# A change to a kernel

A Trainium2 kernel in raw Bass. Each change is traced through the code before it is run; then its result is given, and at the end why.

## The inputs

The reference program's inputs, by name, type and shape:

~~~text
x: float32 [8, 100, 2048]
ctx_4096: float32 [8, 722, 2048]
g_xattn: float32 [1]
g_ffn: float32 [1]
L0_ffn_qweight: int32 [2048, 1536]
L0_ffn_weight_scale: float32 [2048, 1]
L0_ffn_weight_zero_point: float32 [2048, 1]
L0_ffn_bias: float32 [2048]
~~~

## The kernel

This version passes the check below. Parts that the changes do not touch are left out, as marked.

~~~python
from contextlib import ExitStack
import concourse.bass as bass
from concourse import mybir
F32 = mybir.dt.float32
F32R = mybir.dt.float32r
F16 = mybir.dt.float16
I32 = mybir.dt.int32
U16 = mybir.dt.uint16
ALU = mybir.AluOpType
ACT = mybir.ActivationFunctionType
AX = mybir.AxisListType
EPS = 1e-5
X_SCALE = 256.0
BIAS16 = 1024 + 32
def flamingo_block(nc, x, ctx_in, g_xattn, g_ffn, qweight, wscale, wzero, wbias, out):
    B, R, D = x.shape
    K = ctx_in.shape[1]
    N, WP = qweight.shape
    P = 128
    CH = D // P
    GW = K // 2
    assert K % 2 == 0 and GW <= 512 and R <= P
    ROWS = [P, P, GW - 2 * P] * 2
    FIRST = [0, P, 2 * P, GW, GW + P, GW + 2 * P]
    NT = len(ROWS)
    NCH = D // 512
    G4 = D // 4
    LAST = B - 1
    RING = 5
    HALVED = 5
    PAIRS = 3
    ORDER = [0, 1, 2, 5, 3, 4]
    LAST_ORDER = [0, 1, 5, 3, 2, 4]
    AHEAD = 3
    MW = GW + GW % 2
    NB = N // 512
    MT = -(-B * R // P)
    MROWS = [min(P, B * R - m * P) for m in range(MT)]
    RT = 4
    EARLY = (LAST * R) // P
    TAIL = MROWS[-1]
    STRIPS = P // 32
    assert TAIL <= 32 and CH % STRIPS == 0 and EARLY == MT - 2
    with ExitStack() as stack:
        def sb(name, shape, dt=F32):
            return stack.enter_context(nc.sbuf_tensor(name, shape, dt))
        def psum(name, shape):
            return stack.enter_context(nc.psum_tensor(name, shape, F32))
        def sem(name):
            return stack.enter_context(nc.semaphore(name))
        x1_dram = nc.dram_tensor("x1_scratch", (B, R, D), F32, kind="Internal").ap()
        rows_dram = nc.dram_tensor("rows_scratch", (B * R, D), F32, kind="Internal").ap()
        rs_dram = nc.dram_tensor("rs_scratch", (B * R, 1), F32, kind="Internal").ap()
        x1_rows = x1_dram.rearrange("b r d -> (b r) d")
        out_rows = out.rearrange("b r n -> (b r) n")
        raw = sb("raw", [P, 2, NT, D])
        xT_tail = sb("xT_tail", [P, 2, CH, 32], F16)
        with ExitStack() as attention:
            qT = attention.enter_context(nc.sbuf_tensor("qT", [P, 2, CH, R], F32R))
            khi, klo = (attention.enter_context(nc.sbuf_tensor(name, [P, RING, MW], F32R)) for name in ("khi", "klo"))
        consts = sb("consts", [P, 3, D])
        sb("consts_rest", [P, 736])
        assert 3 * D + 736 >= 2 * CH * R + 2 * RING * MW + 32
        xa = sb("xa", [P, D])
        xres = [sb(f"xres{k}", [P, D]) for k in range(2)]
        E = sb("E", [P, 2, GW])
        ph = sb("ph", [P, 2, HALVED, R], F32R)
        pT = sb("pT", [P, R])
        ident = sb("ident", [P, P])
        ident16 = sb("ident16", [P, P], F16)
        fold = sb("fold", [P, 32])
        fold_r = sb("fold_r", [P, 32], F32R)
        stats = sb("stats", [P, 2, NCH, 6])
        mr = sb("mr", [P, 2, 2])
        ln = sb("ln", [P, 2, 4])
        half = sb("half", [P, 1])
        soft = sb("soft", [P, 2, 4])
        shift = sb("shift", [P, 2])
        rsum = sb("rsum", [P, 2])
        rneg = sb("rneg", [P, 2])
        rs_all = sb("rs_all", [P, MT])
        gates = sb("gates", [P, 2])
        scale = sb("scale", [P, 2])
        tg = sb("tg", [P, 3])
        with ExitStack() as attention:
            vhi, vlo = (attention.enter_context(nc.sbuf_tensor(name, [P, PAIRS, D], F32R)) for name in ("vhi", "vlo"))
        with ExitStack() as ahead:
            parts_hi, parts_lo = (ahead.enter_context(nc.sbuf_tensor(name, [P, 512], F32R)) for name in ("parts_hi", "parts_lo"))
        late = sb("late", [P, 2 * PAIRS, D])
        def region(par, t, n=1):
            return raw[:, par, t:t + n, :].rearrange("p t d -> p (t d)")
        wraw = [region(0, 2 * k)[:, 0:WP].bitcast(I32) for k in range(2)]
        unp = [region(0, 1)[:, k * 1024:(k + 1) * 1024].bitcast(U16).rearrange("p (j g) -> p j g", j=4) for k in range(2)]
        WT = [region(0, 4, 2).bitcast(F16).rearrange("p (c n) -> p c n", c=CH),
              region(1, 3, 2).bitcast(F16).rearrange("p (c n) -> p c n", c=CH)]
        wn = [xa[:, k * 1024:(k + 1) * 1024].bitcast(F16) for k in range(2)]
        scB, bB, cB = (consts[:, k, :] for k in range(3))
        xrow = [xa[:, :], region(1, 2), late[:, 2, :]]
        XROW = [(0, 0), (0, 1), (1, 0), (0, 2), (2, 0), (1, 1), (0, 3)]
        xT = [b.bitcast(F16).rearrange("p (h c r) -> p h c r", h=2, c=CH)
              for b in (region(0, 3), region(1, 0), region(1, 1), late[:, 4, :], region(1, 5), xres[LAST % 2][:, :])] + [xT_tail]
        x1t = [late[:, 3, k * 512:(k + 1) * 512] for k in range(4)]
        ot = [late[:, 5, k * 512:(k + 1) * 512] for k in range(4)]
        S = psum("S", [P, 2, 512])
        S0 = psum("S0", [P, 2, 512])
        pv = [psum(f"pv{n}", [P, 512]) for n in range(2)] + [S0[:, n, :] for n in range(2)]
        T = [psum(f"T{k}", [P, 512]) for k in range(2)] + pv[0:2]
        ACC = [S[:, 0, :], S[:, 1, :]] + [b[:, :] for b in pv[0:2]] + pv[2:]
        NA = len(ACC)
        s_raw = [[sem(f"s_raw{p}{t}") for t in range(NT)] for p in range(2)]
        s_first = [[[sem(f"s_first{b}{g}{c}") for c in range(NCH)] for g in range(2)] for b in range(2)]
        s_xa0 = [sem(f"s_xa0{c}") for c in range(NCH)]
        s_xa = sem("s_xa")
        s_xres = [sem(f"s_xres{k}") for k in range(2)]
        s_gate = sem("s_gate")
        s_x1out = [sem(f"s_x1out{k}") for k in range(2)]
        s_rsout = sem("s_rsout")
        s_rsin = [sem(f"s_rsin{k}") for k in range(2)]
        s_w = [sem(f"s_w{k}") for k in range(2)]
        s_rowsout = sem("s_rowsout")
        s_xrow = [sem(f"s_xrow{k}") for k in range(3)]
        s_scB, s_bB, s_cB = sem("s_scB"), sem("s_bB"), sem("s_cB")
        s_x1t = [sem(f"s_x1t{k}") for k in range(4)]
        s_out = [sem(f"s_out{k}") for k in range(4)]
        s_id0 = sem("s_id0")
        s_id = sem("s_id")
        s_half = sem("s_half")
# ... lines 128 to 148 left out
        s_q = sem("s_q")
        s_shift = sem("s_shift")
        s_phi = sem("s_phi")
        s_vhi = sem("s_vhi")
        s_vlo = sem("s_vlo")
        s_vused = sem("s_vused")
        s_rows = sem("s_rows")
        s_rs = sem("s_rs")
# ... lines 157 to 175 left out
        FILL = {}
        fills = [0] * len(T)
        def fill(kind, i, n, first=0):
            for f in range(first, first + n):
                k = f % 4 if kind == "S" or kind == "q" and i < 2 else f % 2
                FILL[kind, i, f] = k, fills[k]
                fills[k] += 1
# ... lines 183 to 207 left out
        fill("W", RT + 3, 2)
        def bank(kind, i, f):
            return FILL[kind, i, f]
        def w_tiles_after(nb, m):
            if m == 4 and nb + 2 < NB:
                return [(nb + 2) * RT]
            if m < RT - 1 and 1 <= nb < NB - 1:
                return [(nb + 1) * RT + m + 1]
            return []
        def tile(j):
            nb, p = divmod(j, MT)
            return nb, p if nb < NB - 1 or p < MT - 2 else 2 * MT - 3 - p
        def batches_for(m):
            return -(-min(B * R, (m + 1) * P) // R)
        def halved(b):
            return HALVED if b < LAST else PAIRS
        def lo_made(eng, b, t):
            eng.wait_ge(s_vlo, b * HALVED + t + 1)
        def x1_stored(eng, n):
            for k in range(2):
                eng.wait_ge(s_x1out[k], 16 * len(range(k, n, 2)))
        block = stack.enter_context(nc.Block())
        @block.sync
        def _(sp):
            def load_ctx(b, t):
                sp.dma_start(raw[0:ROWS[t], b % 2, t, :], ctx_in[b, FIRST[t]:FIRST[t] + ROWS[t], :]).then_inc(s_raw[b % 2][t], 16)
            def used(b, t):
                if t < halved(b):
                    lo_made(sp, b, t)
                    if b == 0:
                        sp.wait_ge(s_scores, 1)
                else:
                    sp.wait_ge(s_pvt, b + 1)
            def next_x(b):
                k, u = bank("q", b - 1, 3)
                sp.wait_ge(s_turned[k], u + 1)
                sp.dma_start(xa[0:R, :], x[b]).then_inc(s_xa, 16)
            def next_xres(i):
                if i >= 2:
                    sp.wait_ge(s_rowsout, 16 * (i - 1))
                sp.dma_start(xres[i % 2][0:R, :], x[i]).then_inc(s_xres[i % 2], 16)
            def x1_out(i):
                sp.wait_ge(s_x1, i * NCH + NCH)
                sp.dma_start(x1_dram[i], xres[i % 2][0:R, :]).then_inc(s_x1out[i % 2], 16)
            def rows_out(i):
                sp.wait_ge(s_rows, i + 1)
                src = xres[i % 2 if i < LAST else 1 - i % 2]
                sp.dma_start(rows_dram[i * R:(i + 1) * R, :], src[0:R, :]).then_inc(s_rowsout, 16)
            def piece(c):
                return slice(c * 512, (c + 1) * 512)
            for c in (0, 2):
                sp.dma_start(xa[0:R, piece(c)], x[0, :, piece(c)]).then_inc(s_xa0[c], 16)
            def context_pieces(b):
                for g in range(2):
                    for c in range(NCH):
                        for t in range(3 * g, 3 * g + 3):
                            sp.dma_start(raw[0:ROWS[t], b, t, piece(c)],
                                         ctx_in[b, FIRST[t]:FIRST[t] + ROWS[t], piece(c)]).then_inc(s_first[b][g][c], 16)
            context_pieces(0)
            next_x(1)
# ... lines 268 to 286 left out
            def load_w(n):
                if n >= 2:
                    sp.wait_ge(s_u, n - 1)
                sp.dma_start(wraw[n % 2], qweight[n * P:(n + 1) * P, :]).then_inc(s_w[n % 2], 16)
            def load_rows(m):
                if m == 0:
                    k, u = bank("q", LAST, 3)
                    sp.wait_ge(s_turned[k], u + 1)
                elif m == 4:
                    sp.wait_ge(s_pv, B * NCH)
                elif XROW[m][1]:
                    k, u = bank("x", XROW.index((XROW[m][0], XROW[m][1] - 1)), 3)
                    sp.wait_ge(s_turned[k], u + 1)
                sp.wait_ge(s_rowsout, 16 * batches_for(m))
                k, u = XROW[m]
                sp.dma_start(xrow[k][0:MROWS[m], :], rows_dram[m * P:m * P + MROWS[m], :]).then_inc(s_xrow[k], 16)
            def load_x1(j):
                nb, m = tile(j)
                r = MROWS[m]
                if j == 0:
                    x1_stored(sp, LAST)
                if nb == 0 and m == EARLY:
                    x1_stored(sp, B)
                if j >= 4:
                    sp.wait_ge(s_o, j - 3)
                sp.dma_start(x1t[j % 4][0:r, :], x1_rows[m * P:m * P + r, nb * 512:(nb + 1) * 512]).then_inc(s_x1t[j % 4], 16)
# ... lines 313 to 332 left out
            load_w(RT)
            rows_out(LAST - 1)
            load_rows(3)
            load_w(RT + 1)
            load_rows(4)
            load_w(RT + 2)
            x1_out(LAST)
            for j in range(2):
                load_x1(j)
            sp.wait_ge(s_rsout, 16 * LAST)
            sp.dma_start(rs_all[:, 0:EARLY], rs_dram[0:EARLY * P, :].rearrange("(m p) o -> p (m o)", p=P),
                         allow_slow_non_contiguous=True).then_inc(s_rsin[0], 16)
            rows_out(LAST)
            for j in range(2, 4):
                load_x1(j)
            load_w(RT + 3)
            load_rows(5)
            load_rows(6)
            sp.wait_ge(s_rsout, 16 * B)
            for k in range(EARLY, MT):
                sp.dma_start(rs_all[0:MROWS[k], k:k + 1], rs_dram[k * P:k * P + MROWS[k], :],
                             allow_slow_non_contiguous=True).then_inc(s_rsin[1], 16)
            for j in range(NB * MT - 1):
                    nb, m = tile(j)
                    r = MROWS[m]
                    sp.wait_ge(s_o, j + 1)
                    sp.dma_start(out_rows[m * P:m * P + r, nb * 512:(nb + 1) * 512], ot[j % 4][0:r, :]).then_inc(s_out[j % 4], 16)
                    if j + 4 < NB * MT:
                        load_x1(j + 4)
                    if nb == 0 and m in (1, 3):
                        load_w(2 * RT + m // 2)
                    for n in w_tiles_after(nb, m):
# ... lines 365 to 368 left out
            for h in range(2):
                sp.wait_ge(s_o, j + 1 + h)
                sp.dma_start(out_rows[m * P:m * P + MROWS[m], nb * 512 + 256 * h:nb * 512 + 256 * h + 256],
                             ot[j % 4][0:MROWS[m], 256 * h:256 * h + 256]).then_inc(s_last, 16)
            for k in range(4):
                sp.wait_ge(s_out[k], 16 * len(range(k, NB * MT - 1, 4)))
            sp.wait_ge(s_last, 32)
        @block.gpsimd
        def _(pool):
# ... lines 378 to 391 left out
            def rstd(k, b):
                q = done[0]
                done[0] += 1
                vt, y0, a, c = (ln[0:R, k, i:i + 1] for i in range(4))
                to = X_SCALE if k else 1.0
                dst = mr[0:R, k, 1:2] if k or b >= 2 else scale[0:R, b:b + 1]
                pool.wait_ge(s_aggr[k], b + 1)
                pool.tensor_scalar(vt, mr[0:R, k, 1:2], EPS, None, ALU.add).then_inc(s_var, 1)
                pool.wait_ge(s_var, q + 1)
                pool.tensor_tensor(y0, vt, half[0:R, :], ALU.pow).then_inc(s_pow, 1)
                pool.wait_ge(s_pow, q + 1)
                pool.tensor_tensor(a, y0, y0, ALU.mult).then_inc(s_nt, 1)
                pool.wait_ge(s_nt, q * 4 + 1)
                pool.tensor_tensor(a, a, vt, ALU.mult).then_inc(s_nt, 1)
                pool.wait_ge(s_nt, q * 4 + 2)
                pool.tensor_scalar(c, a, -0.5 * to, 1.5 * to, ALU.mult, ALU.add).then_inc(s_nt, 1)
                pool.wait_ge(s_nt, q * 4 + 3)
                pool.tensor_tensor(dst, y0, c, ALU.mult).then_inc(s_nt, 1)
                pool.wait_ge(s_nt, q * 4 + 4)
                pool.tensor_tensor(a, mr[0:R, k, 0:1], dst, ALU.mult).then_inc(s_shift, 1)
                pool.wait_ge(s_shift, q + 1)
                pool.tensor_scalar(shift[0:R, k:k + 1], a, -1.0, None, ALU.mult).then_inc(s_rstd[k], 1)
            def context_lo(b, t):
                r = ROWS[t]
                pool.wait_ge(s_vhi, b * HALVED + t + 1)
                k = (b * HALVED + t) % PAIRS
                pool.tensor_tensor(vlo[0:r, k, :], raw[0:r, b % 2, t, :], vhi[0:r, k, :].bitcast(F32),
                                   ALU.subtract).then_inc(s_vlo, 1)
            def rs_out(i):
                pool.wait_ge(s_rows, i + 1)
                if i >= 2:
                    pool.wait_ge(s_rsout, 16 * (i - 1))
                pool.tensor_scalar(rneg[0:R, i % 2:i % 2 + 1], rsum[0:R, i % 2:i % 2 + 1], -1.0, None, ALU.mult).then_inc(s_rs, 1)
                pool.wait_ge(s_rs, i + 1)
                if i >= 1:
                    pool.wait_ge(s_rsout, 16 * i)
                pool.dma_start(rs_dram[i * R:(i + 1) * R, :], rneg[0:R, i % 2:i % 2 + 1]).then_inc(s_rsout, 16)
            rstd(0, 0)
            rstd(0, 1)
            pool.wait_ge(s_q, NCH + 1)
            for t in range(PAIRS):
                context_lo(0, t)
            for i in range(B):
                if i + 2 < B:
                    rstd(0, i + 2)
                if i == LAST - 1:
                    rstd(1, i - 1)
                for t in range(PAIRS, halved(i)):
                    context_lo(i, t)
                if i >= 1 and i != LAST - 1:
                    rstd(1, i - 1)
                if i < LAST:
                    for t in range(PAIRS):
                        context_lo(i + 1, t)
                if i >= 1:
                    rs_out(i - 1)
            rstd(1, LAST)
            rs_out(LAST)
        @block.scalar
        def _(act):
            def copied(kind, i, f, dst, src, **how):
                k, u = bank(kind, i, f)
                act.wait_ge(s_turned[k], u + 1)
                act.activation(dst, src(T[k]), ACT.Copy, **how).then_inc(s_free[k], 1)
            def queries(b, fills=range(4)):
                for f in fills:
                    k, u = bank("q", b, f)
                    act.wait_ge(s_turned[k], u + 1)
                    act.activation(qT[:, 0, 4 * f:4 * f + 4, :], T[k][:, 0:4 * R].rearrange("p (c r) -> p c r", r=R),
                                   ACT.Copy).then_inc(s_qhi, 1)
            def keys_hi(b, between):
                for f in range(2 * CH):
                    if f in between:
                        between[f]()
                    k, u = bank("S", b, f)
                    act.wait_ge(s_turned[k], u + 1)
                    act.activation(khi[:, (b * 2 * CH + f) % RING, 0:GW], T[k][:, 0:GW], ACT.Copy).then_inc(s_khi, 1)
            def context_hi(b, t):
                n = b * HALVED + t
                if n >= PAIRS:
                    was, tile = divmod(n - PAIRS, HALVED)
                    if tile == ORDER[-1]:
                        act.wait_ge(s_pv, was * NCH + NCH)
                    else:
                        act.wait_ge(s_vused, was * (HALVED - 1) + tile + 1)
                act.activation(vhi[0:ROWS[t], n % PAIRS, :], raw[0:ROWS[t], b % 2, t, :], ACT.Copy).then_inc(s_vhi, 1)
            def ln1_norm(b):
                act.wait_ge(s_rstd[0], b + 1)
                act.activation(xa[0:R, :], xa[0:R, :], ACT.Identity, bias=shift[0:R, 0:1], scale=mr[0:R, 0, 1:2]).then_inc(s_q, 1)
            def ln2_norm(b):
                act.wait_ge(s_rstd[1], b + 1)
                if b < LAST:
                    act.wait_ge(s_x1out[b % 2], 16 * (b // 2) + 16)
                else:
                    act.wait_ge(s_rowsout, 16 * LAST)
                if b >= 2:
                    act.wait_ge(s_rs, b - 1)
                dst = xres[b % 2 if b < LAST else 1 - b % 2]
                act.activation(dst[0:R, :], xres[b % 2][0:R, :], ACT.Identity, bias=shift[0:R, 1:2], scale=mr[0:R, 1, 1:2],
                               accum_out=rsum[0:R, b % 2:b % 2 + 1]).then_inc(s_rows, 1)
            def exps(b):
                if b >= 1:
                    k, u = bank("P", b - 1, 1)
                    act.wait_ge(s_turned[k], u + 1)
                act.wait_ge(s_nmax, b + 1)
                act.activation(E[0:R, :, :], (S if b else S0)[0:R, :, 0:GW], ACT.Exp, bias=soft[0:R, b % 2, 0:1],
                               scale=scale[0:R, b:b + 1] if b < 2 else 1.0, accum_out=soft[0:R, b % 2, 1:2]).then_inc(s_exp, 1)
            def probs(b):
                k, u = bank("P", b, 0)
                act.wait_ge(s_turned[k], u + 1)
                act.activation(ph[:, 0, 0:2, :], T[k][:, 0:2 * R].rearrange("p (t r) -> p t r", r=R), ACT.Copy)
                act.activation(ph[0:ROWS[2], 0, 2, :], T[k][0:ROWS[2], 2 * R:3 * R], ACT.Copy).then_inc(s_phi, 1)
                k, u = bank("P", b, 1)
                act.wait_ge(s_turned[k], u + 1)
                if b >= 1:
                    act.wait_ge(s_pv, b * NCH)
                src = T[k][:, 0:2 * R].rearrange("p (t r) -> p t r", r=R)
                if b < LAST:
                    act.activation(pT[0:ROWS[5], :], T[k][0:ROWS[5], 2 * R:3 * R], ACT.Copy)
                    act.activation(ph[:, 0, 3:5, :], src, ACT.Copy).then_inc(s_phi, 1)
                else:
                    act.activation(E[:, :, 0:R], src, ACT.Copy).then_inc(s_phi, 1)
            def rows_hi(m, half):
                if m == 5:
                    x1_stored(act, B)
                r = MROWS[m]
                for f in (2 * half, 2 * half + 1):
                    k, u = bank("x", m, f)
                    act.wait_ge(s_turned[k], u + 1)
                    act.activation(xT[m][:, 0, 4 * f:4 * f + 4, :], T[k][:, :].rearrange("p (c r) -> p c r", r=r),
                                   ACT.Copy).then_inc(s_hi, 1)
            def tail_hi():
                k, u = bank("x", MT - 1, 0)
                act.wait_ge(s_turned[k], u + 1)
                act.activation(xT[MT - 1][:, 0, :, :], T[k][:, :].rearrange("p (c r) -> p c r", r=TAIL), ACT.Copy).then_inc(s_hi, 1)
            def weights(n):
                nb, rt = divmod(n, RT)
                for f in range(2):
                    copied("W", n, f, WT[nb % 2][:, 8 * f:8 * f + 8, rt * P:(rt + 1) * P],
                           lambda t: t[:, :].bitcast(F16).rearrange("p (c n) -> p c n", n=P), bias=-float(BIAS16))
            def weights_exact(n):
                if n >= 2 * RT + 2:
                    act.wait_ge(s_wt[(n - 2) % RT], 16 * ((n - 2) // RT - 1))
                act.wait_ge(s_u, n + 1)
                act.activation(wn[n % 2], unp[n % 2].rearrange("p j g -> p (j g)").bitcast(F16), ACT.Copy,
                               bias=-float(BIAS16)).then_inc(s_wn, 1)
            def weights_turned(n):
                nb, rt = divmod(n, RT)
                act.wait_ge(s_y, (nb - 1) * MT)
                act.wait_ge(s_wn, n - 2 * RT + 1)
                act.dma_start_transpose(WT[nb % 2][:, :, rt * P:(rt + 1) * P], wn[n % 2]).then_inc(s_wt[rt], 16)
            def strips(nb):
                if nb == 0:
                    act.wait_ge(s_fold, 1 + STRIPS)
                    act.activation(fold_r[:, :], fold[:, :], ACT.Copy).then_inc(s_fold_r, 1)
                else:
                    act.wait_ge(s_y, nb * MT)
                act.wait_ge(s_strips, nb + 1)
                j = nb * MT + MT - 1 - (nb == NB - 1)
                act.activation(parts_hi[:, :], ACC[j % NA][:, :], ACT.Copy).then_inc(s_parts_hi, 1)
            for c in (1, 3):
                act.dma_start(xa[0:R, c * 512:(c + 1) * 512], x[0, :, c * 512:(c + 1) * 512]).then_inc(s_xa0[c], 16)
            queries(0)
            keys_hi(0, {17: lambda: context_hi(0, 0), 22: lambda: context_hi(0, 1), 27: lambda: context_hi(0, 2)})
            queries(1)
            act.dma_start(xa[0:R, :], x[2]).then_inc(s_xa, 16)
            def first_exps():
                exps(0)
                act.wait_ge(s_gate, 32)
                act.activation(tg[:, 0:2], gates[:, :], ACT.Tanh).then_inc(s_tanh, 1)
            for i in range(LAST):
                between = {}
                if i == 0:
                    between[7] = first_exps
                if i >= 1:
# ... lines 567 to 621 left out
        def _(dve):
            def stats_piece(k, b, src, c):
                dve.bn_stats(stats[0:R, k, c, :], src[0:R, c * 512:(c + 1) * 512]).then_inc(s_stat[k], 1)
            def mean_and_variance(k, b):
                dve.wait_ge(s_stat[k], b * NCH + NCH)
                if k == 0 and b in (1, 2):
                    dve.wait_ge(s_rstd[0], b)
                if b >= 1:
                    dve.wait_ge(s_rows if k else s_q, b if k else NCH + b - 1)
                dve.bn_aggr(mr[0:R, k, :], stats[0:R, k, :, :].rearrange("p a b -> p (a b)")).then_inc(s_aggr[k], 1)
            def ln1_stats(b, c):
                if b == 0:
                    dve.wait_ge(s_xa0[c], 16)
                elif c == 0:
                    dve.wait_ge(s_xa, 16 * b)
                stats_piece(0, b, xa, c)
                if c == NCH - 1:
                    mean_and_variance(0, b)
            def centred(b):
                dve.wait_ge(s_aggr[0], b + 1)
                for p in [xa[0:R, c * 512:(c + 1) * 512] for c in range(NCH)] if b == 0 else [xa[0:R, :]]:
                    dve.tensor_scalar(p, p, mr[0:R, 0, 0:1], None, ALU.subtract).then_inc(s_q, 1)
            def row_max(b):
                dve.wait_ge(s_scores, b + 1)
                nmax = soft[0:R, b % 2, 0:1]
                scores = S if b else S0
                if b >= 2:
                    dve.tensor_reduce(nmax, scores[0:R, :, 0:GW], AX.XY, ALU.max, negate=True).then_inc(s_nmax, 1)
                else:
                    dve.tensor_reduce(nmax, scores[0:R, :, 0:GW], AX.XY, ALU.max, negate=True).then_inc(s_max, 1)
                    dve.wait_ge(s_max, b + 1)
                    dve.wait_ge(s_rstd[0], b + 1)
                    dve.tensor_scalar(nmax, nmax, scale[0:R, b:b + 1], None, ALU.mult).then_inc(s_nmax, 1)
            def coef(b):
                dve.wait_ge(s_exp, b + 1)
                dve.reciprocal(soft[0:R, b % 2, 2:3], soft[0:R, b % 2, 1:2]).then_inc(s_rcp, 1)
                if b == 0:
                    dve.wait_ge(s_tanh, 1)
                dve.wait_ge(s_rcp, b + 1)
                dve.tensor_scalar(soft[0:R, b % 2, 3:4], soft[0:R, b % 2, 2:3], tg[0:R, 0:1], None, ALU.mult).then_inc(s_coef, 1)
            def residual(i):
                dve.wait_ge(s_xres[i % 2], 16 * (i // 2) + 16)
                dve.wait_ge(s_coef, i + 1)
                for n in range(NCH):
                    dve.wait_ge(s_pv, i * NCH + n + 1)
                    piece = xres[i % 2][0:R, n * 512:(n + 1) * 512]
                    dve.scalar_tensor_tensor(out=piece, in0=pv[n][0:R, :], scalar=soft[0:R, i % 2, 3:4], in1=piece,
                                             op0=ALU.mult, op1=ALU.add).then_inc(s_x1, 1)
            def ln2_stats(i):
                dve.wait_ge(s_x1, i * NCH + NCH)
                for c in range(NCH):
                    stats_piece(1, i, xres[i % 2], c)
                mean_and_variance(1, i)
            def probs_lo(b):
# ... lines 676 to 683 left out
                if b == LAST:
                    dve.tensor_copy(pT[0:ROWS[5], :], T[k][0:ROWS[5], 2 * R:3 * R]).then_inc(s_free[k], 1)
                    return
                dve.tensor_tensor(ph[:, 1, 3:5, :], T[k][:, 0:2 * R].rearrange("p (t r) -> p t r", r=R),
                                  ph[:, 0, 3:5, :].bitcast(F32), ALU.subtract).then_inc(s_free[k], 1)
            def rows_lo(m, half):
                r = MROWS[m]
                for f in (2 * half, 2 * half + 1):
                    k, u = bank("x", m, f)
                    dve.wait_ge(s_hi, 4 * m + f + 1)
                    hi, lo = (xT[m][:, h, 4 * f:4 * f + 4, :] for h in range(2))
                    dve.tensor_tensor(lo, T[k][:, :].rearrange("p (c r) -> p c r", r=r), hi, ALU.subtract).then_inc(s_free[k], 1)
            def tail_lo():
                k, u = bank("x", MT - 1, 0)
                dve.wait_ge(s_hi, 4 * (MT - 1) + 1)
                hi, lo = (xT[MT - 1][:, h, :, :] for h in range(2))
                dve.tensor_tensor(lo, T[k][:, :].rearrange("p (c r) -> p c r", r=TAIL), hi, ALU.subtract).then_inc(s_free[k], 1)
# ... lines 701 to 720 left out
            def unpack(n):
                for k in range(5):
                    unpack_piece(n, k)
            def scale_and_bias():
                dve.wait_ge(s_scB, 16)
                dve.tensor_scalar(scB, scB, tg[:, 2:3], None, ALU.mult).then_inc(s_k, 1)
                dve.wait_ge(s_bB, 16)
                dve.tensor_scalar(bB, bB, tg[:, 1:2], None, ALU.mult).then_inc(s_consts, 1)
            def shares():
                dve.wait_ge(s_cB, 16)
                dve.wait_ge(s_k, 1)
                dve.scalar_tensor_tensor(out=cB, in0=cB, scalar=32.0, in1=scB, op0=ALU.subtract, op1=ALU.mult).then_inc(s_consts, 1)
            def before(j):
                nb, m = tile(j)
                r, cols, t = MROWS[m], slice(nb * 512, (nb + 1) * 512), x1t[j % 4]
                if j == 0:
                    dve.wait_ge(s_consts, 2)
                    dve.wait_ge(s_rsin[0], 16)
                if nb == 0 and m == EARLY:
                    dve.wait_ge(s_rsin[1], 16 * (MT - EARLY))
                dve.wait_ge(s_x1t[j % 4], 16 * (j // 4) + 16)
                dve.scalar_tensor_tensor(out=t[0:r, :], in0=cB[0:r, cols], scalar=rs_all[0:r, m:m + 1], in1=t[0:r, :],
                                         op0=ALU.mult, op1=ALU.add).then_inc(s_e1, 1)
                dve.wait_ge(s_e1, j + 1)
                dve.tensor_tensor(t[0:r, :], t[0:r, :], bB[0:r, cols], ALU.add).then_inc(s_e2, 1)
            def after(j):
                nb, m = tile(j)
                r, o = MROWS[m], ot[j % 4]
                if j >= 4:
                    dve.wait_ge(s_out[j % 4], 16 * (j // 4))
                halves = 2 if j == NB * MT - 1 else 1
                w = 512 // halves
                for h in range(halves):
                    part, cols = slice(h * w, (h + 1) * w), slice(nb * 512 + h * w, nb * 512 + (h + 1) * w)
                    dve.wait_ge(s_y, j + 1 + h)
                    dve.tensor_tensor(o[0:r, part], ACC[(j + h) % NA][0:r, part], scB[0:r, cols], ALU.mult).then_inc(s_mul, 1)
                    dve.wait_ge(s_mul, j + 1 + h)
                    dve.wait_ge(s_e2, j + 1)
                    dve.tensor_tensor(o[0:r, part], o[0:r, part], x1t[j % 4][0:r, part], ALU.add).then_inc(s_o, 1)
            def strips_lo(nb):
                j = nb * MT + MT - 1 - (nb == NB - 1)
                dve.wait_ge(s_parts_hi, nb + 1)
                dve.tensor_tensor(parts_lo[:, :], ACC[j % NA][:, :], parts_hi[:, :].bitcast(F32), ALU.subtract).then_inc(s_parts, 1)
            def queries_lo(b, fills=range(4)):
                for f in fills:
                    k, u = bank("q", b, f)
                    dve.wait_ge(s_qhi, 4 * b + f + 1)
                    dve.tensor_tensor(qT[:, 1, 4 * f:4 * f + 4, :], T[k][:, 0:4 * R].rearrange("p (c r) -> p c r", r=R),
                                      qT[:, 0, 4 * f:4 * f + 4, :].bitcast(F32), ALU.subtract).then_inc(s_free[k], 1)
            def keys_lo(b, between):
                for f in range(2 * CH):
                    if f in between:
                        between[f]()
                    k, u = bank("S", b, f)
                    slot = (b * 2 * CH + f) % RING
                    dve.wait_ge(s_khi, b * 2 * CH + f + 1)
                    dve.tensor_tensor(klo[:, slot, 0:GW], T[k][:, 0:GW], khi[:, slot, 0:GW].bitcast(F32),
                                      ALU.subtract).then_inc(s_free[k], 1)
            dve.memset(khi[:, :, GW:MW].bitcast(F32), 0.0).then_inc(s_pad, 1)
            dve.memset(klo[:, :, GW:MW].bitcast(F32), 0.0).then_inc(s_pad, 1)
            def pieces_of(b, first, step):
                return {first + step * c: lambda c=c: ln1_stats(b, c) for c in range(NCH)}
            def first_coef():
                coef(0)
                dve.tensor_scalar(tg[:, 2:3], tg[:, 1:2], 1.0 / X_SCALE, None, ALU.mult).then_inc(s_tg, 1)
                dve.wait_ge(s_tg, 1)
            for c in range(NCH):
# ... lines 788 to 863 left out
        def _(pe):
            def turn(kind, i, f, blocks):
                k, u = bank(kind, i, f)
                if u >= 1:
                    pe.wait_ge(s_free[k], u)
                for dst, src, n in blocks:
                    last = pe.transpose(dst(T[k]), src, ident[0:n, 0:n])
                last.then_inc(s_turned[k], 1)
            def written(kind, i, f):
                k, u = bank(kind, i, f)
                pe.wait_ge(s_free[k], u + 1)
            def at(j, width, r=P):
                return lambda t: t[0:r, j * width:(j + 1) * width]
            def queries(b, fills=range(4)):
                for f in fills:
                    if b == 0:
                        pe.wait_ge(s_q, f + 1)
                    elif f == 0:
                        pe.wait_ge(s_q, b + NCH)
                    turn("q", b, f, [(at(j, R), xa[0:R, (4 * f + j) * P:(4 * f + j + 1) * P], R) for j in range(4)])
            def scores(b, between={}):
                into = S if b else S0
                for f in range(2 * CH + AHEAD):
                    if f in between:
                        between[f]()
                    if f < 2 * CH:
# ... lines 890 to 892 left out
                        elif b >= 2 and c == 0:
                            for t in range(3):
                                pe.wait_ge(s_raw[b % 2][3 * g + t], 16 * (b // 2))
                        if b >= 2 and f in (2, 3):
                            pe.wait_ge(s_x1, (b - 2) * NCH + f - 1)
                        turn("S", b, f, [(lambda s, t=t: s[:, t * P:t * P + ROWS[t]],
                                          raw[0:ROWS[t], b % 2, 3 * g + t, c * P:(c + 1) * P], ROWS[t]) for t in range(3)])
                    if f >= AHEAD:
# ... lines 901 to 903 left out
                        if e == 0:
                            if b >= 2:
                                pe.wait_ge(s_exp, b)
                            for d in range(2, 4):
                                written("q", b, d)
                        pe.wait_ge(s_khi, b * 2 * CH + e + 1)
                        for h in range(2):
                            pe.matmul(into[0:R, g, 0:MW], qT[:, h, c, :], khi[:, slot, :], start=(c == 0 and h == 0), stop=False)
# ... lines 912 to 914 left out
            def probs(b):
                pe.wait_ge(s_exp, b + 1)
                for f in range(2):
                    turn("P", b, f, [(at(t, R, ROWS[t]), E[0:R, f, t * P:t * P + ROWS[t]], R) for t in range(3)])
            def attend(b, between={}):
                seen = set()
                for o, t in enumerate(ORDER if b < LAST else LAST_ORDER):
# ... lines 922 to 930 left out
                    if t < halved(b):
# ... lines 932 to 939 left out
                        for a, n in steps:
# ... lines 941 to 943 left out
                            if first and a == 0 and b >= 1:
                                pe.wait_ge(s_x1, (b - 1) * NCH + n + 1)
                            last = pe.matmul(pv[n][0:R, :], ph[0:r, p, t, :], v[0:r, k, n * 512:(n + 1) * 512],
                                             start=(first and a == 0), stop=(final and a == 2))
# ... lines 948 to 962 left out
            def normed(m, fills):
                r = MROWS[m]
                if 0 in fills:
                    pe.wait_ge(s_xrow[XROW[m][0]], 16 * XROW[m][1] + 16)
                for f in fills:
                    n = 512 // r
                    turn("x", m, f, [(at(j, r), xrow[XROW[m][0]][0:r, 4 * gb * P + q:4 * (gb + 1) * P:4], r)
                                     for j in range(n) for q, gb in [divmod(n * f + j, G4 // P)]])
            def weights(n):
                if n == 0:
                    pe.wait_ge(s_id, 2)
                pe.wait_ge(s_u, n + 1)
                for f in range(2):
                    k, u = bank("W", n, f)
                    pe.wait_ge(s_free[k], u)
                    for c in range(8 * f, 8 * f + 8):
                        q, gb = divmod(c, G4 // P)
                        last = pe.transpose(T[k][:, :].bitcast(F16)[:, (c % 8) * P:(c % 8 + 1) * P],
                                            unp[n % 2][:, q, gb * P:(gb + 1) * P].bitcast(F16), ident16[:, :])
                    last.then_inc(s_turned[k], 1)
            def multiply(nb, m, between={}):
# ... lines 984 to 997 left out
                elif j < NA:
                    pe.wait_ge(s_x1, LAST * NCH + j - 1)
                else:
                    pe.wait_ge(s_mul, j - NA + 1)
# ... lines 1002 to 1014 left out
            def multiply_tail(nb):
                j = nb * MT + MT - 1 - (nb == NB - 1)
                if nb == 0:
                    written("x", MT - 1, 0)
                pe.wait_ge(s_mul, j - NA + 1)
                for c in range(0, CH, STRIPS):
                    for h in range(2):
                        for k in range(STRIPS):
                            last = pe.matmul(ACC[j % NA][32 * k:32 * k + TAIL, :], xT[MT - 1][:, h, c + k, :],
                                             WT[nb % 2][:, c + k, :], start=(c == 0 and h == 0),
                                             stop=(c == CH - STRIPS and h == 1), tile_position=(0, 32 * k))
                last.then_inc(s_strips, 1)
            def add_strips(nb):
                j = nb * MT + MT - 1 - (nb == NB - 1)
                pe.wait_ge(s_parts, nb + 1)
                if nb == 0:
                    pe.wait_ge(s_fold_r, 1)
                pe.matmul(ACC[j % NA][0:TAIL, :], fold_r[:, 0:TAIL], parts_hi[:, :], start=True, stop=False)
                pe.matmul(ACC[j % NA][0:TAIL, :], fold_r[:, 0:TAIL], parts_lo[:, :], start=False, stop=True).then_inc(s_y, 1)
            pe.wait_ge(s_id, 1)
            for _ in range(30):
# ... lines 1036 to 1066 left out
_INS = ["x", "ctx_4096", "g_xattn", "g_ffn", "L0_ffn_qweight", "L0_ffn_weight_scale", "L0_ffn_weight_zero_point", "L0_ffn_bias"]
def kernel(**inputs):
# ... lines 1069 to 1073 left out
    for name in _INS:
        a = np.ascontiguousarray(inputs[name])
        arrays[f"in_{name}"] = a
        args.append(nc.dram_tensor(f"in_{name}", a.shape, mybir.dt.from_np(a.dtype), kind="ExternalInput").ap())
    shape = np.asarray(inputs["x"]).shape
    args.append(nc.dram_tensor("out_y", shape, F32, kind="ExternalOutput").ap())
# ... lines 1080 to 1083 left out
~~~

## The check

Each version is built for the chip and then run in the instruction-level simulator with its race detector on. The run must end, and the outputs must be finite and agree with the reference within bounds. A version can fail by a data race, a semaphore race, a deadlock, NaN or inf, wrong values, a read of memory that it has not written, or a refusal by the build. The simulator fills memory that was never written with NaN and refuses most reads of bytes that still belong to an earlier tile.

## Change 1, to the kernel above

~~~diff
--- before.py
+++ after.py
@@ -49,11 +49,11 @@
         def sem(name):
             return stack.enter_context(nc.semaphore(name))
         x1_dram = nc.dram_tensor("x1_scratch", (B, R, D), F32, kind="Internal").ap()
-        rows_dram = nc.dram_tensor("rows_scratch", (B * R, D), F32, kind="Internal").ap()
-        rs_dram = nc.dram_tensor("rs_scratch", (B * R, 1), F32, kind="Internal").ap()
+        rows_dram = nc.dram_tensor("rows_scratch", (B * R, D + 1), F32, kind="Internal").ap()
         x1_rows = x1_dram.rearrange("b r d -> (b r) d")
         out_rows = out.rearrange("b r n -> (b r) n")
-        raw = sb("raw", [P, 2, NT, D])
+        space = sb("raw", [P, 2 * NT * D + 8])
+        raw = space[:, 0:2 * NT * D].rearrange("p (b t d) -> p b t d", b=2, t=NT)
         xT_tail = sb("xT_tail", [P, 2, CH, 32], F16)
         with ExitStack() as attention:
             qT = attention.enter_context(nc.sbuf_tensor("qT", [P, 2, CH, R], F32R))
@@ -61,8 +61,8 @@
         consts = sb("consts", [P, 3, D])
         sb("consts_rest", [P, 736])
         assert 3 * D + 736 >= 2 * CH * R + 2 * RING * MW + 32
-        xa = sb("xa", [P, D])
-        xres = [sb(f"xres{k}", [P, D]) for k in range(2)]
+        xa = sb("xa", [P, D + 8])
+        xres = [sb(f"xres{k}", [P, D + 8]) for k in range(2)]
         E = sb("E", [P, 2, GW])
         ph = sb("ph", [P, 2, HALVED, R], F32R)
         pT = sb("pT", [P, R])
@@ -76,8 +76,6 @@
         half = sb("half", [P, 1])
         soft = sb("soft", [P, 2, 4])
         shift = sb("shift", [P, 2])
-        rsum = sb("rsum", [P, 2])
-        rneg = sb("rneg", [P, 2])
         rs_all = sb("rs_all", [P, MT])
         gates = sb("gates", [P, 2])
         scale = sb("scale", [P, 2])
@@ -87,18 +85,19 @@
         with ExitStack() as ahead:
             parts_hi, parts_lo = (ahead.enter_context(nc.sbuf_tensor(name, [P, 512], F32R)) for name in ("parts_hi", "parts_lo"))
         late = sb("late", [P, 2 * PAIRS, D])
-        def region(par, t, n=1):
-            return raw[:, par, t:t + n, :].rearrange("p t d -> p (t d)")
+        def region(par, t, n=1, by=0):
+            return space[:, (par * NT + t) * D + by:(par * NT + t + n) * D + by]
         wraw = [region(0, 2 * k)[:, 0:WP].bitcast(I32) for k in range(2)]
         unp = [region(0, 1)[:, k * 1024:(k + 1) * 1024].bitcast(U16).rearrange("p (j g) -> p j g", j=4) for k in range(2)]
         WT = [region(0, 4, 2).bitcast(F16).rearrange("p (c n) -> p c n", c=CH),
-              region(1, 3, 2).bitcast(F16).rearrange("p (c n) -> p c n", c=CH)]
+              region(1, 3, 2, 8).bitcast(F16).rearrange("p (c n) -> p c n", c=CH)]
         wn = [xa[:, k * 1024:(k + 1) * 1024].bitcast(F16) for k in range(2)]
         scB, bB, cB = (consts[:, k, :] for k in range(3))
-        xrow = [xa[:, :], region(1, 2), late[:, 2, :]]
+        xrow = [xa[:, 0:D + 1], space[:, (NT + 2) * D:(NT + 3) * D + 1],
+                late[:, 1:3, :].rearrange("p t d -> p (t d)")[:, D - 8:2 * D - 7]]
         XROW = [(0, 0), (0, 1), (1, 0), (0, 2), (2, 0), (1, 1), (0, 3)]
         xT = [b.bitcast(F16).rearrange("p (h c r) -> p h c r", h=2, c=CH)
-              for b in (region(0, 3), region(1, 0), region(1, 1), late[:, 4, :], region(1, 5), xres[LAST % 2][:, :])] + [xT_tail]
+              for b in (region(0, 3), region(1, 0), region(1, 1), late[:, 4, :], region(1, 5, 1, 8), xres[LAST % 2][:, 0:D])] + [xT_tail]
         x1t = [late[:, 3, k * 512:(k + 1) * 512] for k in range(4)]
         ot = [late[:, 5, k * 512:(k + 1) * 512] for k in range(4)]
         S = psum("S", [P, 2, 512])
@@ -114,8 +113,6 @@
         s_xres = [sem(f"s_xres{k}") for k in range(2)]
         s_gate = sem("s_gate")
         s_x1out = [sem(f"s_x1out{k}") for k in range(2)]
-        s_rsout = sem("s_rsout")
-        s_rsin = [sem(f"s_rsin{k}") for k in range(2)]
         s_w = [sem(f"s_w{k}") for k in range(2)]
         s_rowsout = sem("s_rowsout")
         s_xrow = [sem(f"s_xrow{k}") for k in range(3)]
@@ -241,18 +238,18 @@
             def next_x(b):
                 k, u = bank("q", b - 1, 3)
                 sp.wait_ge(s_turned[k], u + 1)
-                sp.dma_start(xa[0:R, :], x[b]).then_inc(s_xa, 16)
+                sp.dma_start(xa[0:R, 0:D], x[b]).then_inc(s_xa, 16)
             def next_xres(i):
                 if i >= 2:
                     sp.wait_ge(s_rowsout, 16 * (i - 1))
-                sp.dma_start(xres[i % 2][0:R, :], x[i]).then_inc(s_xres[i % 2], 16)
+                sp.dma_start(xres[i % 2][0:R, 0:D], x[i]).then_inc(s_xres[i % 2], 16)
             def x1_out(i):
                 sp.wait_ge(s_x1, i * NCH + NCH)
-                sp.dma_start(x1_dram[i], xres[i % 2][0:R, :]).then_inc(s_x1out[i % 2], 16)
+                sp.dma_start(x1_dram[i], xres[i % 2][0:R, 0:D]).then_inc(s_x1out[i % 2], 16)
             def rows_out(i):
                 sp.wait_ge(s_rows, i + 1)
                 src = xres[i % 2 if i < LAST else 1 - i % 2]
-                sp.dma_start(rows_dram[i * R:(i + 1) * R, :], src[0:R, :]).then_inc(s_rowsout, 16)
+                sp.dma_start(rows_dram[i * R:(i + 1) * R, :], src[0:R, 0:D + 1]).then_inc(s_rowsout, 16)
             def piece(c):
                 return slice(c * 512, (c + 1) * 512)
             for c in (0, 2):
@@ -297,6 +294,8 @@
                 elif XROW[m][1]:
                     k, u = bank("x", XROW.index((XROW[m][0], XROW[m][1] - 1)), 3)
                     sp.wait_ge(s_turned[k], u + 1)
+                if XROW[m][1] and m > 1:
+                    sp.wait_ge(s_rs, XROW.index((XROW[m][0], XROW[m][1] - 1)) + 1)
                 sp.wait_ge(s_rowsout, 16 * batches_for(m))
                 k, u = XROW[m]
                 sp.dma_start(xrow[k][0:MROWS[m], :], rows_dram[m * P:m * P + MROWS[m], :]).then_inc(s_xrow[k], 16)
@@ -339,19 +338,12 @@
             x1_out(LAST)
             for j in range(2):
                 load_x1(j)
-            sp.wait_ge(s_rsout, 16 * LAST)
-            sp.dma_start(rs_all[:, 0:EARLY], rs_dram[0:EARLY * P, :].rearrange("(m p) o -> p (m o)", p=P),
-                         allow_slow_non_contiguous=True).then_inc(s_rsin[0], 16)
             rows_out(LAST)
             for j in range(2, 4):
                 load_x1(j)
             load_w(RT + 3)
             load_rows(5)
             load_rows(6)
-            sp.wait_ge(s_rsout, 16 * B)
-            for k in range(EARLY, MT):
-                sp.dma_start(rs_all[0:MROWS[k], k:k + 1], rs_dram[k * P:k * P + MROWS[k], :],
-                             allow_slow_non_contiguous=True).then_inc(s_rsin[1], 16)
             for j in range(NB * MT - 1):
                     nb, m = tile(j)
                     r = MROWS[m]
@@ -417,15 +409,10 @@
                 k = (b * HALVED + t) % PAIRS
                 pool.tensor_tensor(vlo[0:r, k, :], raw[0:r, b % 2, t, :], vhi[0:r, k, :].bitcast(F32),
                                    ALU.subtract).then_inc(s_vlo, 1)
-            def rs_out(i):
-                pool.wait_ge(s_rows, i + 1)
-                if i >= 2:
-                    pool.wait_ge(s_rsout, 16 * (i - 1))
-                pool.tensor_scalar(rneg[0:R, i % 2:i % 2 + 1], rsum[0:R, i % 2:i % 2 + 1], -1.0, None, ALU.mult).then_inc(s_rs, 1)
-                pool.wait_ge(s_rs, i + 1)
-                if i >= 1:
-                    pool.wait_ge(s_rsout, 16 * i)
-                pool.dma_start(rs_dram[i * R:(i + 1) * R, :], rneg[0:R, i % 2:i % 2 + 1]).then_inc(s_rsout, 16)
+            def row_sums(m):
+                k, u = XROW[m]
+                pool.wait_ge(s_xrow[k], 16 * u + 16)
+                pool.tensor_scalar(rs_all[0:MROWS[m], m:m + 1], xrow[k][0:MROWS[m], D:D + 1], -1.0, None, ALU.mult).then_inc(s_rs, 1)
             rstd(0, 0)
             rstd(0, 1)
             pool.wait_ge(s_q, NCH + 1)
@@ -443,10 +430,12 @@
                 if i < LAST:
                     for t in range(PAIRS):
                         context_lo(i + 1, t)
-                if i >= 1:
-                    rs_out(i - 1)
+                if i == LAST:
+                    for m in range(EARLY - 2):
+                        row_sums(m)
             rstd(1, LAST)
-            rs_out(LAST)
+            for m in range(EARLY - 2, MT):
+                row_sums(m)
         @block.scalar
         def _(act):
             def copied(kind, i, f, dst, src, **how):
@@ -477,18 +466,16 @@
                 act.activation(vhi[0:ROWS[t], n % PAIRS, :], raw[0:ROWS[t], b % 2, t, :], ACT.Copy).then_inc(s_vhi, 1)
             def ln1_norm(b):
                 act.wait_ge(s_rstd[0], b + 1)
-                act.activation(xa[0:R, :], xa[0:R, :], ACT.Identity, bias=shift[0:R, 0:1], scale=mr[0:R, 0, 1:2]).then_inc(s_q, 1)
+                act.activation(xa[0:R, 0:D], xa[0:R, 0:D], ACT.Identity, bias=shift[0:R, 0:1], scale=mr[0:R, 0, 1:2]).then_inc(s_q, 1)
             def ln2_norm(b):
                 act.wait_ge(s_rstd[1], b + 1)
                 if b < LAST:
                     act.wait_ge(s_x1out[b % 2], 16 * (b // 2) + 16)
                 else:
                     act.wait_ge(s_rowsout, 16 * LAST)
-                if b >= 2:
-                    act.wait_ge(s_rs, b - 1)
                 dst = xres[b % 2 if b < LAST else 1 - b % 2]
-                act.activation(dst[0:R, :], xres[b % 2][0:R, :], ACT.Identity, bias=shift[0:R, 1:2], scale=mr[0:R, 1, 1:2],
-                               accum_out=rsum[0:R, b % 2:b % 2 + 1]).then_inc(s_rows, 1)
+                act.activation(dst[0:R, 0:D], xres[b % 2][0:R, 0:D], ACT.Identity, bias=shift[0:R, 1:2], scale=mr[0:R, 1, 1:2],
+                               accum_out=dst[0:R, D:D + 1]).then_inc(s_rows, 1)
             def exps(b):
                 if b >= 1:
                     k, u = bank("P", b - 1, 1)
@@ -554,7 +541,7 @@
             queries(0)
             keys_hi(0, {17: lambda: context_hi(0, 0), 22: lambda: context_hi(0, 1), 27: lambda: context_hi(0, 2)})
             queries(1)
-            act.dma_start(xa[0:R, :], x[2]).then_inc(s_xa, 16)
+            act.dma_start(xa[0:R, 0:D], x[2]).then_inc(s_xa, 16)
             def first_exps():
                 exps(0)
                 act.wait_ge(s_gate, 32)
@@ -639,7 +626,7 @@
                     mean_and_variance(0, b)
             def centred(b):
                 dve.wait_ge(s_aggr[0], b + 1)
-                for p in [xa[0:R, c * 512:(c + 1) * 512] for c in range(NCH)] if b == 0 else [xa[0:R, :]]:
+                for p in [xa[0:R, c * 512:(c + 1) * 512] for c in range(NCH)] if b == 0 else [xa[0:R, 0:D]]:
                     dve.tensor_scalar(p, p, mr[0:R, 0, 0:1], None, ALU.subtract).then_inc(s_q, 1)
             def row_max(b):
                 dve.wait_ge(s_scores, b + 1)
@@ -735,9 +722,8 @@
                 r, cols, t = MROWS[m], slice(nb * 512, (nb + 1) * 512), x1t[j % 4]
                 if j == 0:
                     dve.wait_ge(s_consts, 2)
-                    dve.wait_ge(s_rsin[0], 16)
-                if nb == 0 and m == EARLY:
-                    dve.wait_ge(s_rsin[1], 16 * (MT - EARLY))
+                if nb == 0:
+                    dve.wait_ge(s_rs, m + 1)
                 dve.wait_ge(s_x1t[j % 4], 16 * (j // 4) + 16)
                 dve.scalar_tensor_tensor(out=t[0:r, :], in0=cB[0:r, cols], scalar=rs_all[0:r, m:m + 1], in1=t[0:r, :],
                                          op0=ALU.mult, op1=ALU.add).then_inc(s_e1, 1)
~~~

### Trace

1. The diff, in order.
- `rows_dram` grows to D+1 columns; `rs_dram` goes.
- `raw` becomes a view of `space`, with 8 extra columns.
- `xa` and `xres` get 8 extra columns each; `rsum` and `rneg` go.
- `region` gains `by`; `WT[1]` and `xT[4]` move up by 8 columns.
- `xrow[0..2]` become D+1 wide; `xrow[2]` starts 8 columns before late row 2.
- `s_rsout` and `s_rsin` go.
- x loads, x1 stores, `ln1_norm` and `centred` are cut to `0:D`; `rows_out` sends D+1 columns.
- `load_rows` gains a wait on `s_rs`, under `if XROW[m][1] and m > 1`.
- The `rs_dram` loads go.
- Pool's `rs_out` becomes `row_sums(m)`: three in the loop at i == LAST, the rest after `rstd(1, LAST)`.
- `ln2_norm` drops its `s_rs` wait and accumulates into `dst[0:R, D:D + 1]`.
- `before` waits on `s_rs` instead of `s_rsin`.

2. Sizes. `XROW` has 7 entries, so MT = 7 and EARLY = 5. The tail transpose fills 512 columns with CH = 16 blocks, so TAIL = 32 and B*R = 800. D = 2048. R = 100 and B = 8 fit: 700 // 128 = 5. LAST = 7.

3. Space. In bytes per partition: raw 98304, xT_tail 2048, consts 24576, consts_rest 2944, xa 8192, xres 16384, late 49152; together 201600. E is at most 2912 (the assert gives MW <= 364), ph 4000, pT 400, identities 768, folds 256, stats 192, small tensors about 150: roughly 210280. The change adds 32 + 32 + 64 and removes 16, giving about 210390. The Trainium skill's SBUF page gives about 208 KiB usable, 212992 bytes. It fits with about 2.5 KiB left.

4. Do the shifted views stay in bounds and apart? `xrow[1]` covers space columns 8D to 9D inclusive. `WT[1]` covers 9D+8 to 11D+7, and `xT[4]` covers 11D+8 to 12D+7; `space` has 12D+8 columns. `xrow[2]` covers D-8 to 2D-8 of late rows 1 and 2 flattened, so it ends inside row 2, before `x1t` in row 3. The views do not collide.

5. Who writes column D before it is read? `ln2_norm` writes `dst[0:R, D:D + 1]` through `accum_out` and increments `s_rows`. `rows_out(i)` waits `s_rows` at i + 1 and stores D+1 columns from the same tensor (for LAST, both choose `xres[1 - i % 2]`). `load_rows` brings back D+1 columns after `s_rowsout`. The column is written under each name before it is read. An fp32 accumulator output into SBUF and a Pool `tensor_scalar` on SBUF are legal operands.

6. Is the removed `s_rs` wait in `ln2_norm` replaced? It protected `rsum`. The accumulator now lies in xres: for b < LAST, `next_xres(i)` waits `s_rowsout` at 16(i-1), so the store of batch i-2 has landed before the buffer is refilled, and the next accumulation follows `residual` on that data. For LAST, `act.wait_ge(s_rowsout, 16 * LAST)` covers it. That closes.

7. Does DVE read `rs_all` in time? In block 0, `dve.wait_ge(s_rs, m + 1)` follows `row_sums` in the order m = 0..6, each `.then_inc(s_rs, 1)`. Later blocks follow all seven. Closed by that line.

8. Could the waits deadlock? `load_rows(3)` needs `s_rs` at 2. Pool does `row_sums(0)`, `(1)` after `rstd(1, 6)`, which needs x1 of batch 6, and `rows_out(6)` just above it on SP needs the same rstd. `load_rows(5)` needs 3, also within the loop. `load_rows(6)` needs 4, from `row_sums(3)` after `rstd(1, 7)`; `rows_out(LAST)` is earlier on SP and already needs that rstd. `row_sums(3)` needs only `load_rows(3)`. The printed lines show no cycle.

9. `xrow[1]` now also covers raw parity 1, tile 3, column 0, still context of batch 7. Is its PE use over when `load_rows(2)` writes? The function itself waits only `s_rowsout` at 16*4. The place that calls `load_rows(2)`, and the body of `attend`, are left out, so this stays an open risk.

10. Reuse of `xrow[0]`, which is `xa`. Its users are m = 0, 1, 3, 6. Pool reads column D of each: `xrow[k][0:MROWS[m], D:D + 1]`. Each later load must follow that read. For m = 3 the wait is `s_rs` >= 2 and for m = 6 it is `s_rs` >= 4; both cover the preceding user. For m = 1, `XROW[1][1]` is 1 but `m > 1` is false, so there is no `s_rs` wait. `load_rows(1)` waits only for `s_turned` of fill ("x", 0, 3), which says PE finished its transposes, and for `s_rowsout` >= 48.

11. Does anything else order Pool's `row_sums(0)` before that DMA? PE's transposes of m = 0 need only `s_xrow[0]` and free banks. They read columns 0 to D-1 and say nothing of Pool. On Pool, `row_sums(0)` comes at i = 7, after `rstd(1, 6)`. After it, Pool signals only `s_rs` and the increments of `rstd(1, 7)`.

12. Could unprinted lines carry the order? The printed SP tail issues m = 3, 4, 5, 6, so `load_rows(1)` stands in the left-out stretch before `load_w(RT)`, which the diff does not alter. It therefore precedes `rows_out(LAST - 1)`. The increments of `rstd(1, 7)` depend on later things, but its order cannot be carried back to SP there: `s_rs` >= 2 is first demanded at `load_rows(3)`, behind the DMA. The old `s_rs` meant another count, and none of its printed waits was on SP. No printed line gives the order.

13. Effect. Pool may read `xa[:, D]` while or after SP's DMA writes m = 1's sums there. Pool's wait `s_xrow[0]` >= 16 is also met at 32, so it does not hold the old data. Even if timing lets Pool read first, the read and the DMA write of `xa[0:128, D]` are unordered. A late Pool would also give rows 0 to 127 the sums of rows 128 to 255.

14. Weighing. Space, views, column D's producers and the DVE waits close. The tile 3 overlap is possible but depends on unseen lines. The missing `s_rs` >= 1 before `load_rows(1)` is visible and holds on every schedule. The forecast is that the race detector reports the Pool read of `xa` column D against the m = 1 row load.

Verdict before the run: it fails with a data race (chance of passing: 8 in 100).

### Result

The version failed with a data race.

~~~text
RaceCondition: Single-core race (core 0)
READ(raw) without proper synchronization with prior op WRITE(raw) that updates s_xrow1 to 16, but this READ only waited on s_xrow1 >= 0. The prior op is SDMA packets on HWDGE queue of SP (qSPDynamicHW) engines 0,1,2,3,4,5,6,7,8,9,10,11,12,13,14,15 (#124 on engine 0).
Prior Instruction I-253 :  SP DMACopy wait:S[s_rowsout]>=64 out=[dt.float32@raw_set+16384:[[24584, 128], [1, 2049]]] in=[dt.float32@rows_scratch_set+524544:[[2049, 128], [1, 2049]]] queue=qSPDynamicHW mode=Copy oob_is_err=True cce_op=AluOpType.bypass single_packet=False ant_dge_precooked=True  update:S[s_xrow1]+=16
Current Instruction I-6429 :  PE Matmult out=[dt.float32@pv0_set:[[512, 100], [1, 512]]] in=[dt.float32@raw_set+18432:[[24584, 128], [1, 512]], dt.float32@E_set:[[722, 128], [1, 100]]] start_tensor_calc=False stop_tensor_calc=False tile_size=(128, 128) tile_position=(0, 0) 
~~~

## Trying a fix

Step 9: I-253, the m = 2 load, writes columns 16384 to 18432; PE's I-6429 reads column 18432 of batch 7's tile 3. The view must avoid tile 3. Steps 10 to 13 also hold, so m = 0 needs a sum column that m = 1 spares.

~~~diff
--- before.py
+++ after.py
@@ -97,4 +97,7 @@
                 late[:, 1:3, :].rearrange("p t d -> p (t d)")[:, D - 8:2 * D - 7]]
         XROW = [(0, 0), (0, 1), (1, 0), (0, 2), (2, 0), (1, 1), (0, 3)]
+        row_tile = [xrow[k] for k, u in XROW]
+        row_tile[0] = xa[:, 4:D + 5]
+        row_tile[2] = space[:, (NT + 2) * D - 8:(NT + 3) * D - 7]
         xT = [b.bitcast(F16).rearrange("p (h c r) -> p h c r", h=2, c=CH)
               for b in (region(0, 3), region(1, 0), region(1, 1), late[:, 4, :], region(1, 5, 1, 8), xres[LAST % 2][:, 0:D])] + [xT_tail]
@@ -299,5 +302,5 @@
                 sp.wait_ge(s_rowsout, 16 * batches_for(m))
                 k, u = XROW[m]
-                sp.dma_start(xrow[k][0:MROWS[m], :], rows_dram[m * P:m * P + MROWS[m], :]).then_inc(s_xrow[k], 16)
+                sp.dma_start(row_tile[m][0:MROWS[m], :], rows_dram[m * P:m * P + MROWS[m], :]).then_inc(s_xrow[k], 16)
             def load_x1(j):
                 nb, m = tile(j)
@@ -413,5 +416,5 @@
                 k, u = XROW[m]
                 pool.wait_ge(s_xrow[k], 16 * u + 16)
-                pool.tensor_scalar(rs_all[0:MROWS[m], m:m + 1], xrow[k][0:MROWS[m], D:D + 1], -1.0, None, ALU.mult).then_inc(s_rs, 1)
+                pool.tensor_scalar(rs_all[0:MROWS[m], m:m + 1], row_tile[m][0:MROWS[m], D:D + 1], -1.0, None, ALU.mult).then_inc(s_rs, 1)
             rstd(0, 0)
             rstd(0, 1)
@@ -953,5 +956,5 @@
                 for f in fills:
                     n = 512 // r
-                    turn("x", m, f, [(at(j, r), xrow[XROW[m][0]][0:r, 4 * gb * P + q:4 * (gb + 1) * P:4], r)
+                    turn("x", m, f, [(at(j, r), row_tile[m][0:r, 4 * gb * P + q:4 * (gb + 1) * P:4], r)
                                      for j in range(n) for q, gb in [divmod(n * f + j, G4 // P)]])
             def weights(n):
~~~

The m = 2 view ends at column 9D - 8, below tile 3. Its first 8 columns lie in tile 1, likely free once tile 2 is, and xT[2] overwrites them only after all transposes. The m = 0 sum at D + 4 survives the m = 1 load, which ends at D. Nothing grows and no wait is added, so no new cycle arises. The unseen guard before load_rows(2) and unprinted uses of the wider tensors remain the risk. Chance of passing: 80 in 100.

The patched version passed the check.

The run confirms that both moves together pass the check; neither was tested alone, nor was a chip used. Moving the m = 2 view cures the overlap with tile 3, and `xa` column D + 4 lies outside the m = 1 load, so no wait is given up or added. The first 8 columns of the m = 2 view were a guess at the left-out guard before `load_rows(2)`; the run found no race there.

## Why change 1 failed

The rule is in the Trainium skill's page "Trainium Architecture — The Big Picture": unsynced concurrent access to the same memory is a real hazard. Before the change `region(1, 2)` ended inside tile 2, which is copied to `vhi`/`vlo`. `halved(LAST)` is 3, so tile 3 has no such copy: PE reads it from `raw`, and the message shows no wait that orders that read with the m = 2 load. The old width alone protected it. A chip could be harmed too: if the DMA lands first, a row sum replaces context column 0 (not run).

The trace in hindsight. The forecast was right, but mainly by another cause. Step 9 found the reported overlap, then left it open because the place of `load_rows(2)` and the body of `attend` are left out. The result settles that doubt.

Step 14 is false where the detector "reports the Pool read of `xa` column D against the m = 1 row load": it reported PE's read of `raw` against the m = 2 load.

The second fault, Pool's read of `xa` column D with no wait on `s_rs` before `load_rows(1)`, is likely real, but no run showed it; step 12 placed that load by left-out lines. The patched version adds no such wait. It moves the m = 0 sum out of the m = 1 load's reach, so Pool's read no longer needs one.

To carry over. When a staging view laid over a live buffer grows by even one column, find which neighbouring tile owns the added element and who still reads or writes it. Then check that the load is ordered with those accesses as well as with the old region's, or move the view so that it does not need to.
